# A change to a kernel

A Trainium2 kernel in raw Bass. Each change is traced through the code before it is run; then its result is given, and at the end why.

## The inputs

From the reference program:

~~~python
kernel_name = 'mk_flamingo_gated_d2_seqx_r8_f4e8b2'
~~~

The reference program's inputs, by name, type and shape:

~~~text
x: float32 [4, 256, 256]
ctx_2048: float32 [4, 256, 256]
mask_BxS2_bk0: bool [4, 256]
g_xattn: float32 [2]
g_ffn: float32 [2]
L0_ffn_gate_w: float32 [256, 8]
L0_ffn_w1: float32 [8, 256, 896]
L0_ffn_w2: float32 [8, 896, 256]
L0_ffn_w3: float32 [8, 256, 896]
L1_xattn_norm_w: float32 [256]
L1_xattn_wq: float32 [256, 256]
L1_xattn_wk: float32 [256, 256]
L1_xattn_wv: float32 [256, 256]
L1_xattn_wo: float32 [256, 256]
L1_xattn_wg: float32 [256, 256]
L1_ffn_A: float32 [64, 16, 256]
L1_ffn_B: float32 [64, 256, 16]
L1_ffn_W: float32 [256, 256]
L1_ffn_bias: float32 [256]
~~~

## The kernel

This version passes the check below. Parts that the changes do not touch are left out, as marked.

~~~python
from contextlib import ExitStack
import concourse.bass as bass
from concourse import mybir
from concourse.alu_op_type import AluOpType as ALU
ACT = mybir.ActivationFunctionType
F32 = mybir.dt.float32
F32R = mybir.dt.float32r
BF16 = mybir.dt.bfloat16
I32 = mybir.dt.int32
U32 = mybir.dt.uint32
U8 = mybir.dt.uint8
AX_X = mybir.AxisListType.X
RMAX = bass.bass_isa.ReduceOp.max
P = 128
B, S, D = 4, 256, 256
T = B * S // P
TB = S // P
KD = D // P
FP8_MAX, ACT_EPS, W_EPS = 448.0, 1e-4, 1e-6
LN_EPS, RMS_EPS = 1e-5, 1e-6
E_N, M_F, TOPK = 8, 896, 2
MH = M_F // 2
JF = M_F // P
# ... lines 24 to 33 left out
FIRST, OTHERS = range(TB), range(TB, T)
CHUNKS = [range(0, 2), range(2, 4), range(4, 8)]
X2_BANK = [6, 2]
X3_BANK, Q_BANK = [0, 2, 0], [4, 6, 2]
WE = 2 * KD * M_F + JF * D
WP = WE // W_PIECES
RAW, SLOTS_T = 3, 4
# ... lines 41 to 43 left out
NH, HD = 16, 16
ATT_SCALE = HD ** -0.5
HC = 4
NC = NH // HC
NP = NH // 2
Q_PART = (0, 0, 1)
# ... lines 50 to 54 left out
NA, NR, RTOP = 64, 16, 4
AR = NA * NR
JA = AR // P
def column(e, c):
    return 2 * e + c if c < 2 else 2 * E_N + e
# ... lines 60 to 71 stand in the diff
    out = a["out"]
    ctx = ExitStack()
    with ctx:
        def sb(name, shape, dt=F32):
            return ctx.enter_context(nc.sbuf_tensor(name, shape, dt))
        def sem(name):
            return ctx.enter_context(nc.semaphore(name))
# ... lines 79 to 86 left out
        def float32r(name, at, n):
            return nc.alloc_sbuf_tensor_at(name, [P, n], F32R, offset=W_at + 4 * at)
        ident = sb("ident", [P, P])
# ... lines 90 to 103 left out
        psum = [PS[:, i * BANK:(i + 1) * BANK] for i in range(8)]
        psbf = [x.bitcast(BF16) for x in psum]
        at = [0]
# ... lines 107 to 171 left out
        post = {"slots": [0, (RAW - 1) * WE], "last": [(RAW - 1) * WE, RAW * WE], "highs": [RAW * WE, m_next[0]], "beside": [m_next[0], E_N * WE]}
        def room_at(where, n):
            post[where][0] += n
            assert post[where][0] <= post[where][1]
            return post[where][0] - n
        def room(where, n):
            at = room_at(where, n)
# ... lines 179 to 184 stand in the diff
        q_halves = [q_parts[:, j, :].bitcast(F32).rearrange("p (c t) -> p c t", c=KD) for j in range(2)]
        l1_raw_room = room("last", 3 * KD * D)
        x4_r = float32r("x4T_parts", post["last"][0] - 4 * D, 4 * D)
        l1_raw = l1_raw_room.rearrange("p (w t d) -> p w t d", w=3, t=KD)
        wo_wide_room = room("last", KD * NH * 32)
# ... lines 190 to 194 left out
        Qp = float32r("q_packed", f_at, NP * B * S).rearrange("p (h t) -> p h t", h=NP)
        k_at = post["beside"][0]
        room("beside", NP * B * S)
        Kp = float32r("k_packed", k_at, NP * B * S).rearrange("p (h t) -> p h t", h=NP)
        def rows_of(x, i, first, end):
# ... lines 200 to 218 stand in the diff
        attn = [SCR[:, i * NC * S:(i + 1) * NC * S].rearrange("p (c l) -> p c l", c=NC) for i in range(2)]
        assert 2 * NC * S <= T * D
        x3T = SCR[:, T * D:2 * T * D].rearrange("p (k t) -> p k t", k=KD)
        def f_room(at, n):
            return Qp_room[:, at:at + n]
# ... lines 224 to 229 left out
        uT, uT_whole, uT_lo = (x.rearrange("p (j s) -> p j s", j=JA) for x in (uT_flat, uT_whole_flat, uT_lo_flat))
        norm2 = f_room(7 * AR, NA)
        f_top, unrouted = f_room(7 * AR + 64, 8), f_room(7 * AR + 256, NA)
        routes = [f_room(7 * AR + 96 + i * NA, NA) for i in range(2)]
        v_sum = [f_room(7 * AR + 224 + i * NR, NR) for i in range(2)]
# ... lines 235 to 241 stand in the diff
        HALF = NA // 2
        by_row = lambda x: x.rearrange("p (r a) -> p a r", a=NA)
        from_rows = lambda x: x.rearrange("p (a r) -> p a r", r=NR)
        prep_dst = [by_row(aT[:, n // 2, :])[:, (n % 2) * HALF:(n % 2 + 1) * HALF, :] for n in range(4)]
        prep_lo = [by_row(aT_lo[:, n // 2, :])[:, (n % 2) * HALF:(n % 2 + 1) * HALF, :] for n in range(4)]
        prep_view = [from_rows] * 4 + [lambda x: x] * 5
        prep_src.append([w_raw[:, o, k * P:(k + 1) * P] for k in range(KD) for o in range(KD)])
# ... lines 249 to 255 stand in the diff
        rms = small(T)
        root_spare = small(1)
        mx = small(TB * NH).rearrange("p (t h) -> p t h", t=TB)
        mneg = small(TB * NH).rearrange("p (t h) -> p t h", t=TB)
# ... lines 260 to 335 left out
        s_dn = sem("down_step_done")
        s_yTs, s_yp, s_ys = sem("yT_in_sbuf"), sem("y_in_psum"), sem("y_weighed")
        s_ov_index, s_ov_tiles, s_ov_hT, s_ov_hTs, s_ov_steps = (sem(f"overflow_{x}") for x in ("index", "tiles", "hT", "hTs", "steps"))
# ... lines 339 to 346 left out
        s_kv, s_kvc = sem("kv_products_done"), sem("kv_products_copied")
        s_kpart = sem("key_parts_made")
# ... lines 349 to 355 stand in the diff
        s_l1T, s_l1Tc = sem("layer1_weights_transposed"), sem("layer1_transposes_copied")
# ... lines 357 to 363 stand in the diff
        s_spread = sem("spread_made")
        s_sumst, s_sum, s_inv, s_invw = sem("sums_stored"), sem("sums_landed"), sem("inverses_stored"), sem("inverses_spread_in_sbuf")
        s_og = sem("out_gated")
        s_gt, s_gtc = sem("gate_product_done"), sem("gate_done")
        s_prep, s_preph, s_prepc = (sem(f"map_weights_{x}") for x in ("transposed", "high", "low"))
        s_xlo, s_ulo, s_vs = sem("x4T_low_done"), sem("uT_low_done"), sem("routed_sum_done")
        s_biasr, s_uTw = sem("bias_parts_done"), sem("uT_whole_copied")
        s_S, s_mx = sem("scores_done"), sem("score_max_done")
        s_nm, s_nmp, s_nmc, s_nmd = sem("max_parts_done"), sem("max_transposed"), sem("max_copied"), sem("max_rows_landed")
        s_ST, s_pt = sem("scoresT_done"), sem("probs_done")
        s_PV = sem("pv_done")
        s_vw = sem("values_widened")
# ... lines 376 to 384 left out
        def _(sp):
# ... lines 386 to 418 left out
            for e in range(RAW, E_N):
                sp.wait_ge(s_dn, JF * (e - RAW + 1))
# ... lines 421 to 429 left out
            for i in range(2):
                sp.dma_start(rows_of(Kp, i, ROWS_QK, ROWS_S), ROW_d[0:1, :].unsqueeze(1).to_broadcast([1, NP, B * S])).then_inc(s_kp, 16)
                sp.dma_start(rows_of(Kp, i, ROWS_S, ROWS_ST), ROW_d[1:2, :].unsqueeze(1).to_broadcast([2, NP, B * S])).then_inc(s_kp, 16)
            sp.wait_ge(s_dn, JF * (E_N - 2))
# ... lines 434 to 439 stand in the diff
                with sp.Fori(0, NOV) as i:
                    with sp.If(i < n_over):
# ... lines 442 to 452 left out
            for i, tiles in enumerate(CHUNKS):
                t0, t1 = tiles[0], tiles[-1] + 1
# ... lines 455 to 463 stand in the diff
                for n, j in enumerate(Q_PART):
                    for i in range(2):
                        sp.dma_start(rows_of(Qp, i, n * HD, (n + 1) * HD)[:, :, part],
                                     QP_d[j].rearrange("(h i d) t -> i d h t", i=2, d=HD)[i][:, :, part]).then_inc(s_qpk[h], 16)
            def max_rows(b):
                sp.wait_ge(s_nmc, b + 1)
                for j in range(2):
# ... lines 471 to 477 stand in the diff
                             a["L1_ffn_B"][:, j * P:(j + 1) * P, :].rearrange("a p r -> p a r")).then_inc(s_ffb, 16)
            def inverses_through_memory(b):
                sp.wait_ge(s_A, NC * b + NC)
                sp.dma_start(SUM_d.rearrange("(c j) l -> j c l", j=HC), attn[b % 2][HD:P:32, :, :]).then_inc(s_sumst, 16)
                sp.wait_ge(s_sumst, 16 * (b + 1))
                sp.dma_start(sums, SUM_d.rearrange("h (i x) -> (h i) x", x=NH * S // P)).then_inc(s_sum, 16)
                sp.wait_ge(s_r, b + 1)
                sp.dma_start(INV_d.rearrange("h (i x) -> (h i) x", x=NH * S // P), sums).then_inc(s_inv, 16)
                sp.wait_ge(s_inv, 16 * (b + 1))
                for j in range(HC):
# ... lines 488 to 496 stand in the diff
            with sp.Fori(0, T) as t:
                store(t)
            sp.wait_ge(s_out, 16 * T)
        @block.gpsimd
        def _(pool):
# ... lines 502 to 561 left out
            def key_parts(c):
# ... lines 563 to 565 left out
                nc.gpsimd.tensor_tensor(k_low[:, half], k32[:, half], k_high[:, half].bitcast(F32), ALU.subtract).then_inc(s_kpart, 1)
# ... lines 567 to 581 left out
            def widen_values(b):
                nc.gpsimd.tensor_copy(v_wide[:, :, :, 0:HD],
                                      v_rows[:, bass.ds(b * TB * D, TB * D)].rearrange("p (m h d) -> p m h d", m=TB, d=HD)).then_inc(s_vw, 1)
            def prepare():
                pool.wait_ge(s_dn, JF * (E_N - 2))
# ... lines 587 to 591 left out
                nc.gpsimd.affine_select(out=heads, in_=heads, compare_op=ALU.not_equal, fill=1.0,
                                        base=0, pattern=[[-HC, NC], [-1, HC], [0, 32]], channel_multiplier=1).then_inc(s_spread, 1)
# ... lines 594 to 655 left out
            def uT_low(t):
                for h in range(2):
                    pool.wait_ge(s_uTw, 2 * t + h + 1)
                    half = slice(4 * h, 4 * h + 4)
                    nc.gpsimd.tensor_tensor(uT_lo[:, half, :], uT_whole[:, half, :], uT[:, half, :].bitcast(F32), ALU.subtract).then_inc(s_ulo, 1)
# ... lines 661 to 680 left out
        def _(act):
# ... lines 682 to 686 left out
            for n in range(2):
                nc.scalar.activation(kv_wT[:, n, :, :], psum[n].rearrange("p (k c) -> p k c", k=KD), ACT.Copy).then_inc(s_kvTc, 1)
            act.wait_ge(s_kvT, 2)
            for n in range(4):
                nc.scalar.activation(ctxT[:, n // 2, (n % 2) * BANK:(n % 2 + 1) * BANK], psum[2 + n], ACT.Copy).then_inc(s_kvTc, 1)
# ... lines 692 to 695 left out
            for n, bank in enumerate((0, 1, 6, 7)):
                act.wait_ge(s_kv, n + 1)
                nc.scalar.activation(k32[:, n * BANK:(n + 1) * BANK], psum[bank], ACT.Copy).then_inc(s_kvc, 1)
            def split_high(e, n):
                if n == 0:
                    act.wait_ge(s_w[e % RAW], 48 * (e // RAW + 1))
                    if e >= 2:
                        act.wait_ge(s_h3, JF * (e - 1))
                if n == 4 and e >= 2:
                    act.wait_ge(s_dn, JF * (e - 1))
                part = slice(n * WP, (n + 1) * WP)
                nc.scalar.activation(w_hi[e % 2][:, part], wt(e)[:, part], ACT.Copy).then_inc(s_whi, 1)
            act.wait_ge(s_tr, 1)
            for k in range(KD):
                nc.scalar.activation(qxT[:, k, :], psbf[4 + k][:, 0:T * P], ACT.Copy).then_inc(s_trc, 1)
# ... lines 711 to 713 left out
            nc.scalar.activation(qcT[:, 0, :], psbf[2][:, 0:T * P], ACT.Copy).then_inc(s_trc, 1)
# ... lines 715 to 719 left out
            for t in range(T):
                act.wait_ge(s_xa, t + 1)
                for n in range(TB):
                    last = nc.scalar.activation(cs[:, t * D + n * P:t * D + (n + 1) * P], psum[t][:, n * P:(n + 1) * P], ACT.Copy,
                                                scale=coef[:, t, 0, n:n + 1])
                last.then_inc(s_blk, 1)
            root(2, EARLY)
            def copy_values(n):
                act.wait_ge(s_kv, n + 5)
                nc.scalar.activation(v32[:, n * BANK:(n + 1) * BANK], psum[n], ACT.Copy).then_inc(s_kvc, 1)
# ... lines 730 to 733 left out
            for n in range(4):
# ... lines 735 to 737 left out
                nc.scalar.activation(xnT[:, n % 2, (n // 2) * BANK:(n // 2 + 1) * BANK], psum[X2_BANK[n // 2] + n % 2], ACT.Copy).then_inc(s_x2Tc, 1)
# ... lines 739 to 742 left out
            def x_high(e):
                act.wait_ge(s_xTp, e + 1)
                nc.scalar.activation(xT_hi[e % 2], banks(6), ACT.Copy).then_inc(s_xhi, 1)
# ... lines 746 to 750 left out
            def h_high(n):
                act.wait_ge(s_hm, n + 1)
                if n >= SLOTS_T:
                    act.wait_ge(s_dn, n - SLOTS_T + 1)
                nc.scalar.activation(hT_hi[:, n % SLOTS_T, :], h_s[n % 2], ACT.Copy).then_inc(s_hhi, 1)
            def copy_yT(e):
                act.wait_ge(s_dn, JF * (e + 1))
                if e:
                    act.wait_ge(s_yp, e)
                nc.scalar.activation(yT_s[:, :, 0:CAP], banks(4), ACT.Copy).then_inc(s_yTs, 1)
            def weigh_y(e, c):
# ... lines 762 to 765 left out
                nc.scalar.activation(ys[e % 2][0:n, c, :], psum[6 + c // 2][0:n, (c % 2) * D:(c % 2 + 1) * D], ACT.Copy,
                                     scale=slot_gate[0:n, col:col + 1]).then_inc(s_ys, 1)
# ... lines 768 to 791 left out
            with act.If(0 < n_over):
                with act.Fori(0, NOV) as i:
                    with act.If(i < n_over):
                        act.wait_ge(s_xTp, i + E_N + 1)
                        nc.scalar.activation(xoT, psum[6][:, 0:D].rearrange("p (k s) -> p k s", k=KD), ACT.Copy).then_inc(s_xhi, 1)
# ... lines 797 to 800 left out
                        act.wait_ge(s_dn, i + NSTEP + 1)
                        nc.scalar.activation(yo, psum[7][:, 0:D], ACT.Copy, scale=slot_gate[:, bass.ds(i + NCOL, 1)]).then_inc(s_ys, 1)
                act.sem_inc(s_alone, 1)
            nc.scalar.activation(root_spare, eps_ln[:, 0:1], ACT.Sqrt)
# ... lines 805 to 810 stand in the diff
                nc.scalar.activation(rms[:, t], rms[:, t], ACT.Sqrt).then_inc(s_std, 1)
            root(4, FIRST)
            root_rms(5, FIRST)
            for i, tiles in enumerate(CHUNKS):
                at, n = tiles[0] * P, len(tiles) * P
                for k in range(KD):
                    act.wait_ge(s_x3T, 2 * i + k + 1)
                    nc.scalar.activation(x3T[:, k, at:at + n], psum[X3_BANK[i] + k][:, 0:n], ACT.Copy,
                                         scale=nw[:, k:k + 1]).then_inc(s_x3Tc, 1)
# ... lines 820 to 822 left out
                for c in range(KD):
                    act.wait_ge(s_q, 2 * i + c + 1)
                    nc.scalar.activation(q_parts[:, 0, c * B * S + at:c * B * S + at + n], psum[Q_BANK[i] + c][:, 0:n], ACT.Copy, scale=ATT_SCALE).then_inc(s_qh, 1)
# ... lines 826 to 829 left out
            for n in range(2):
                nc.scalar.activation(wo_wT[:, 2 * n:2 * n + 2, :], psum[2 + n].rearrange("p (c o) -> p c o", c=2), ACT.Copy).then_inc(s_l1Tc, 1)
            def copy_x4T(t, u, bank=4, at=0):
                act.wait_ge(s_fT, t + 1)
                if not isinstance(t, int) or t >= 2:
                    act.wait_ge(s_xlo, t - 1)
# ... lines 836 to 844 stand in the diff
                    act.wait_ge(s_ST, g + 1)
                    if hp % 2 == 0 and (not isinstance(b, int) or g >= 4):
                        act.wait_ge(s_PV, b * 4 + hp // 2 - 1)
                    nc.scalar.activation(probs[hp % 4].rearrange("p g m l -> p (g m l)"), PS[:, 2 * BANK:4 * BANK], ACT.Exp).then_inc(s_pt, 1)
                    if hp == 0 and b:
# ... lines 850 to 862 stand in the diff
                    copy_chunk(b, 3, u)
            def copy_chunk(b, c, u):
                act.wait_ge(s_PV, b * 4 + c + 1)
                if c == 0 and (not isinstance(b, int) or b >= 2):
                    act.wait_ge(s_O, b - 1)
                nc.scalar.activation(attn[u][:, c, :], psum[6][:, 0:S], ACT.Copy).then_inc(s_A, 1)
# ... lines 869 to 875 left out
            def copy_uT(t):
                for h in range(2):
# ... lines 878 to 880 left out
                    src = psum[4 + h].rearrange("p (j s) -> p j s", s=P)
                    nc.scalar.activation(uT[:, 4 * h:4 * h + 4, :], src, ACT.Copy).then_inc(s_uTc, 1)
                    nc.scalar.activation(uT_whole[:, 4 * h:4 * h + 4, :], src, ACT.Copy).then_inc(s_uTw, 1)
# ... lines 884 to 904 left out
        def _(v):
# ... lines 906 to 964 left out
            nc.vector.tensor_tensor(qx_bf, xs, mag, ALU.subtract).then_inc(s_qx, 1)
# ... lines 966 to 968 left out
            nc.vector.tensor_tensor(qc_bf, cs, mag_c, ALU.subtract).then_inc(s_qc, 1)
# ... lines 970 to 1023 left out
            nc.vector.tensor_tensor(wtk[:, 0:T], t8[:, :, 1], t8[:, :, 0], ALU.subtract).then_inc(s_dl, 1)
# ... lines 1025 to 1088 left out
            def x_low(e):
                v.wait_ge(s_xhi, e + 1)
                nc.vector.tensor_tensor(xT_lo[e % 2], banks(6), xT_hi[e % 2].bitcast(F32), ALU.subtract).then_inc(s_xlo2, 1)
# ... lines 1092 to 1095 left out
            def h_low(n):
                v.wait_ge(s_hhi, n + 1)
                nc.vector.tensor_tensor(hT_lo[:, n % SLOTS_T, :], h_s[n % 2], hT_hi[:, n % SLOTS_T, :].bitcast(F32), ALU.subtract).then_inc(s_hlo, 1)
# ... lines 1099 to 1117 left out
            with v.If(0 < n_over):
# ... lines 1119 to 1140 left out
                with v.Fori(0, NOV) as i:
                    with v.If(i < n_over):
# ... lines 1143 to 1149 left out
                        nc.vector.tensor_copy(hoT[:, 4:JF, :], psum[5][:, 0:(JF - 4) * P].rearrange("p (j s) -> p j s", s=P)).then_inc(s_ov_hTs, 1)
# ... lines 1151 to 1157 left out
            def both_norms(n, tiles):
                t = slice(tiles[0], tiles[-1] + 1)
# ... lines 1160 to 1165 stand in the diff
            both_norms(5, FIRST)
            normalise(x3n, FIRST).then_inc(s_x3n, 1)
            for i in (1, 2):
                v.wait_ge(s_x2[i], 16)
            variances(OTHERS)
            mean_square(6, OTHERS)
            both_norms(7, OTHERS)
            for tiles in CHUNKS[1:]:
                normalise(x3n, tiles).then_inc(s_x3n, 1)
            for i, tiles in enumerate(CHUNKS):
                at, n = tiles[0] * P, len(tiles) * P
                for c in range(KD):
                    part = slice(c * B * S + at, c * B * S + at + n)
                    v.wait_ge(s_qh, 2 * i + c + 1)
                    nc.vector.scalar_tensor_tensor(q_parts[:, 1, part], psum[Q_BANK[i] + c][:, 0:n], ATT_SCALE, q_parts[:, 0, part].bitcast(F32),
                                                   ALU.mult, ALU.subtract).then_inc(s_qp, 1)
            nc.vector.tensor_copy(ones_part[0:1, :], ones_row[0:1, :])
            link(nc.vector.tensor_copy(bias_parts[0:1, 0:D], bias_row[0:1, :]))
            nc.vector.tensor_tensor(bias_parts[0:1, D:2 * D], bias_row[0:1, :], bias_parts[0:1, 0:D].bitcast(F32), ALU.subtract).then_inc(s_biasr, 1)
            by_head = mx.rearrange("p t (i h) -> p i t h", i=2)
            def max_pair(b, hp):
                if b and hp == 0:
                    v.wait_ge(s_nm, b)
                v.wait_ge(s_S, b * NP + hp + 1)
                at = pair_banks(b, hp)
                nc.vector.tensor_reduce(by_head[:, :, :, hp], PS[:, at * BANK:(at + 2) * BANK].rearrange("p (i t m) -> p i t m", i=2, t=TB),
                                        AX_X, ALU.max).then_inc(s_mx, 1)
            def max_parts(b):
                v.wait_ge(s_mx, b * NP + NP)
                nc.vector.tensor_scalar(mneg, mx, -1.0, NO_KEY, ALU.mult, ALU.min).then_inc(s_nm, 1)
            def max_copy(b):
# ... lines 1197 to 1199 left out
                at = max_bank(b)
                nc.vector.tensor_copy(mT[0:NH, 0, :], psum[at][0:NH, 0:S]).then_inc(chain, 1)
                v.wait_ge(chain, b + 1)
                nc.vector.tensor_tensor(mT[0:NH, 1, :], psum[at][0:NH, 0:S], mT[0:NH, 0, :].bitcast(F32), ALU.subtract).then_inc(s_nmc, 1)
            def invert_sums(b):
                if b < THROUGH_MEMORY:
                    v.wait_ge(s_sum, 16 * (b + 1))
                    raw, done = sums, sums
                else:
                    v.wait_ge(s_D0, b + 1 - THROUGH_MEMORY)
                    raw, done = inv_raw[0:NH, :], inv[0:NH, :]
                nc.vector.tensor_scalar(raw, sums if b < THROUGH_MEMORY else psum[7][0:NH, 0:S], 1.0 / -MASKED, None, ALU.max).then_inc(chain2, 1)
                v.wait_ge(chain2, b + 1)
                nc.vector.reciprocal(done, raw).then_inc(s_r, 1)
            def apply_inverses(b, g, u):
                half = attn[u][:, 2 * g:2 * g + 2, :].rearrange("p c l -> p (c l)")
                if b < THROUGH_MEMORY:
                    v.wait_ge(s_invw, 16 * HC * (b + 1))
                    inverses = inv_wide[:, 2 * g:2 * g + 2, :].rearrange("p c l -> p (c l)")
                else:
                    v.wait_ge(s_rp, 2 * (b - THROUGH_MEMORY) + g + 1)
                    inverses = psum[7]
                nc.vector.tensor_tensor(half, half, inverses, ALU.mult).then_inc(s_an, 1)
            def gate_out(b):
                v.wait_ge(s_O, b + 1)
# ... lines 1225 to 1235 stand in the diff
                nc.vector.tensor_scalar(x4n[u], X[:, bass.ds(t, 1), :].rearrange("p t d -> p (t d)"), mean_of(t), rstd[:, bass.ds(t, 1)],
                                        ALU.subtract, ALU.mult).then_inc(s_xf, 1)
            def mean_of(t):
                return mv[:, bass.ds(t, 1), 0:1].rearrange("p t o -> p (t o)")
# ... lines 1240 to 1273 stand in the diff
            max_copy(0)
            for hp in range(AHEAD):
                max_pair(1, hp)
# ... lines 1277 to 1284 stand in the diff
            FS = 4
            def route(t, u):
# ... lines 1287 to 1336 left out
        def _(pe):
# ... lines 1338 to 1440 left out
            def down(e, j):
# ... lines 1442 to 1456 left out
                last.then_inc(s_dn, 1)
# ... lines 1458 to 1479 left out
            with pe.If(0 < n_over):
# ... lines 1481 to 1483 left out
                with pe.Fori(0, NOV) as i:
                    with pe.If(i < n_over):
# ... lines 1486 to 1506 left out
                        last.then_inc(s_dn, 1)
# ... lines 1508 to 1512 left out
            for n in range(2):
                for k in range(KD):
# ... lines 1515 to 1524 stand in the diff
                    last.then_inc(s_x3T, 1)
                pe.wait_ge(s_x3Tc, 2 * i + 2)
                for c in range(KD):
                    for k in range(KD):
                        last = nc.tensor.matmul(psum[Q_BANK[i] + c][:, 0:n], qg_wT[:, 0, k, c * P:(c + 1) * P], x3T[:, k, at:at + n],
                                                start=(k == 0), stop=(k == KD - 1))
                    last.then_inc(s_q, 1)
            def gate(t):
                for k in range(KD):
                    last = nc.tensor.matmul(psum[4 + t // 2][:, (t % 2) * D:(t % 2 + 1) * D], x3T[:, k, t * P:(t + 1) * P], qg_wT[:, 1, k, :],
                                            start=(k == 0), stop=(k == KD - 1))
                if t % 2:
# ... lines 1537 to 1544 stand in the diff
                    for lt in range(TB):
                        for i in range(2):
                            rows = slice(i * ROW_HALF, i * ROW_HALF + ROWS_S)
                            last = nc.tensor.matmul(psum[at + i][:, lt * S:(lt + 1) * S], Qp[rows, hp, b * S + lt * P:b * S + (lt + 1) * P],
# ... lines 1549 to 1567 left out
            def pv(b, c):
                pe.wait_ge(s_pt, b * 8 + 2 * c + 2)
                if c == 0:
                    pe.wait_ge(s_vw, b + 1)
# ... lines 1572 to 1579 left out
            def gather_sums(b, u):
                pe.wait_ge(s_A, b * 4 + 4)
                if not isinstance(b, int) or b:
                    pe.wait_ge(s_og, b)
                for c in range(NC):
                    last = nc.tensor.matmul(psum[7][0:NH, 0:S], sum_cols[:, c * NH:(c + 1) * NH], attn[u][:, c, :],
                                            start=(c == 0), stop=(c == NC - 1))
                last.then_inc(s_D0, 1)
            def inverse_rows(b, g):
                pe.wait_ge(s_r, b + 1)
                if g:
                    pe.wait_ge(s_an, 2 * b + 1)
                for c in range(2):
                    last = nc.tensor.matmul(psum[7][:, c * S:(c + 1) * S], spread[:, 2 * g + c, :], inv, start=True, stop=True)
                last.then_inc(s_rp, 1)
            def out_product(b, u, lt):
# ... lines 1596 to 1602 stand in the diff
                    last = nc.tensor.matmul(psum[7][:, lt * D:(lt + 1) * D], attn[u][:, c, lt * P:(lt + 1) * P], wo_wT[:, c, :],
# ... lines 1604 to 1619 stand in the diff
                for k in range(KD):
                    last = nc.tensor.transpose(psum[bank][:, at + k * P:at + (k + 1) * P], x4n[u][:, k * P:(k + 1) * P], ident[:, :])
                last.then_inc(s_fT, 1)
            def attention(b, u):
                ahead = b + 1 < B
                for hp in range(8):
# ... lines 1626 to 1667 stand in the diff
                    last = nc.tensor.transpose(psum[2 + c // 2][:, (c % 2) * D + o * P:(c % 2) * D + (o + 1) * P],
                                               wo_wide[:, o, c * HC:(c + 1) * HC, :].rearrange("p h w -> p (h w)"), ident[:, :])
# ... lines 1670 to 1672 left out
            pe.wait_ge(s_qpk[1], 16 * 2 * len(Q_PART))
# ... lines 1674 to 1679 left out
            def vectors(t, u):
                pe.wait_ge(s_fTc, 2 if isinstance(t, int) and t == 0 else t + 1)
                if isinstance(t, int) and t == 0:
                    pe.wait_ge(s_prepc, len(prep_src))
# ... lines 1684 to 1704 left out
            def base(t, u):
# ... lines 1706 to 1713 left out
                acc = psum[6 + u][:, 0:D]
                for h in range(2):
                    nc.tensor.matmul(acc, ones_part[0:1, :], bias_parts[0:1, h * D:(h + 1) * D], start=(h == 0), stop=False)
                for k in range(KD):
                    nc.tensor.matmul(acc, x4T[u][:, k, :], wT[:, k, :], start=False, stop=False)
                    nc.tensor.matmul(acc, x4T[u][:, k, :], wT_lo[:, k, :], start=False, stop=False)
                    nc.tensor.matmul(acc, x4T_lo[u][:, k, :], wT[:, k, :], start=False, stop=False)
            def delta_high(t, u, h):
                pe.wait_ge(s_uTc, 2 * t + h + 1)
# ... lines 1723 to 1729 stand in the diff
                    pe.wait_ge(s_ulo, 2 * t + h + 1)
                    for j in range(4 * h, 4 * h + 4):
                        last = nc.tensor.matmul(acc, uT_lo[:, j, :], bT[:, j, :], start=False, stop=(j == JA - 1))
                last.then_inc(s_D, 1)
            def maps(t, u, ahead=3):
# ... lines 1735 to 1780 left out
~~~

## The check

Each version is built for the chip and then run in the instruction-level simulator with its race detector on. The run must end, and the outputs must be finite and agree with the reference within bounds. A version can fail by a data race, a semaphore race, a deadlock, NaN or inf, wrong values, a read of memory that it has not written, or a refusal by the build. The simulator fills memory that was never written with NaN and refuses most reads of bytes that still belong to an earlier tile.

## Change 1, to the kernel above

~~~diff
--- before.py
+++ after.py
@@ -60,12 +60,16 @@
 def pair_ahead(b, hp):
     return (b + 1, AHEAD + hp) if hp < NP - AHEAD else (b + 2, hp - AHEAD)
 def pair_banks(b, hp):
-    return 4 * (hp % 2) if b else 0
+    return (4 if b else 2) * (hp % 2)
 def max_bank(b):
     return 7 if b else 0
-THROUGH_MEMORY = 2
+THROUGH_MEMORY = 3
+MAPS_EARLY = 4
+MAP_STEPS = {(B - 2, 5): 4, (B - 2, 6): 5, (B - 2, 7): 6, (B - 1, 1): 7, (B - 1, 2): 8}
 def score_groups(b, hp):
-    return 3 if b == 0 or hp in (1, 3, 5) else 1
+    return (3, 2 + hp % 2, 2 - hp % 2)[b]
+def map_bank(n):
+    return 2 * (n < MAPS_EARLY) + n % 2
 def bc(ap, n):
     return ap.unsqueeze(2).to_broadcast([ap.shape[0], ap.shape[1], n])
 def flamingo(nc, a):
@@ -179,6 +183,8 @@
             return W[:, at:at + n]
         def room_r(where, name, n):
             return float32r(name, room_at(where, n), n)
+        probs_w = room("highs", 4 * 1024)
+        a_raw = probs_w[:, 0:JA * D].rearrange("p (j d) -> p j d", j=JA)
         q_at = post["highs"][0]
         q_parts_room = room("highs", 2 * KD * B * S)
         q_parts = float32r("q_parts", q_at, 2 * KD * B * S).rearrange("p (j n) -> p j n", j=2)
@@ -200,19 +206,19 @@
             return x[i * ROW_HALF + first:i * ROW_HALF + end].bitcast(F32)
         v_wide = room("beside", TB * NH * 32).rearrange("p (m h w) -> p m h w", m=TB, h=NH)
         v_rows = room("last", T * D)
-        bT_lo = float32r("bT_low", post["last"][0] - T * D, T * D).rearrange("p (j d) -> p j d", j=JA)
-        probs_w = room("highs", 4 * 1024)
-        wT_lo = float32r("wT_low", E_N * WE + 2 * T * D, KD * D).rearrange("p (k n) -> p k n", k=KD)
+        bT_lo = [float32r(name, at, JA // 2 * D).rearrange("p (j d) -> p j d", j=JA // 2)
+                 for name, at in (("bT_low_first", E_N * WE + T * D + NC * S), ("bT_low_second", post["last"][0] - T * D))]
+        wT_lo = float32r("wT_low", q_at + KD * AR + 2 * KD * D, KD * D).rearrange("p (k n) -> p k n", k=KD)
         probs = [probs_w[:, i * 1024:(i + 1) * 1024].rearrange("p (g m l) -> p g m l", g=2, m=TB) for i in range(4)]
         gate_s = room("slots", T * D)
         misc_room = room_r("beside", "bias_parts", 2 * D + P)
         inv_raw, inv = room("slots", S), room("last", S)
         spread = room("last", NC * P).rearrange("p (c m) -> p c m", c=NC)
         o_tmp = room("highs", TB * D)
-        a_raw = room("highs", JA * D).rearrange("p (j d) -> p j d", j=JA)
         b_raw = q_parts_room[:, 0:KD * AR].rearrange("p (j n) -> p j n", j=KD)
         w_raw = q_parts_room[:, KD * AR:KD * AR + KD * D].rearrange("p (t d) -> p t d", t=KD)
         aT = room_r("highs", "aT_high", KD * AR).rearrange("p (k n) -> p k n", k=KD)
+        aT_lo = room_r("highs", "aT_low", KD * AR).rearrange("p (k n) -> p k n", k=KD)
         bT = room_r("highs", "bT_high", JA * D).rearrange("p (j d) -> p j d", j=JA)
         wT = float32r("wT_high", q_at + KD * AR + KD * D, KD * D).rearrange("p (k n) -> p k n", k=KD)
         x3n = SCR[:, 0:T * D]
@@ -235,7 +241,6 @@
         mT = float32r("max_rows", E_N * WE + 2 * T * D, 2 * S).rearrange("p (j l) -> p j l", j=2)
         inv_wide = SCR[:, T * D:T * D + NC * S].rearrange("p (c l) -> p c l", c=NC)
         sums = small(NH * S // P)
-        aT_lo = float32r("aT_low", E_N * WE + T * D, KD * AR).rearrange("p (k n) -> p k n", k=KD)
         bias_parts, ones_part = misc_room[:, 0:2 * D], misc_room[:, 2 * D:2 * D + P]
         assert AR == B * S and 7 * AR + 256 + NA * RTOP <= NP * B * S
         prep_src = [[a_raw[:, (n % 2) * 4 + j, (n // 2) * P:(n // 2 + 1) * P] for j in range(4)] for n in range(4)]
@@ -249,7 +254,7 @@
         prep_dst.append(wT.rearrange("p k n -> p (k n)"))
         prep_src += [[b_raw[:, o, j * P:(j + 1) * P] for j in (2 * n, 2 * n + 1) for o in range(KD)] for n in range(JA // 2)]
         prep_lo.append(wT_lo.rearrange("p k n -> p (k n)"))
-        prep_lo += [bT_lo[:, 2 * n:2 * n + 2, :].rearrange("p j d -> p (j d)") for n in range(JA // 2)]
+        prep_lo += [bT_lo[n // 2][:, 2 * (n % 2):2 * (n % 2) + 2, :].rearrange("p j d -> p (j d)") for n in range(JA // 2)]
         prep_scale = [1.0] * 5 + [1.0 / RTOP ** 2] * 4
         prep_dst += [bT[:, 2 * n:2 * n + 2, :].rearrange("p j d -> p (j d)") for n in range(JA // 2)]
         nw = small(KD)
@@ -349,7 +354,7 @@
         s_maskrow = sem("mask_row_made")
         s_kvst, s_kpst = sem("values_and_rows_stored"), sem("key_parts_stored")
         s_prew = sem("layer1_weights_landed")
-        s_ffw = sem("ffn1_weights_landed")
+        s_ffa, s_ffw = sem("ffn1_A_landed"), sem("ffn1_W_landed")
         s_kp = sem("keys_packed")
         s_vr = sem("values_landed")
         s_wop = sem("wo_widened")
@@ -357,7 +362,7 @@
         s_x3n = sem("x3n_done")
         s_x3T, s_x3Tc = sem("x3n_transposed"), sem("x3n_transposes_copied")
         s_q, s_qh, s_qp = sem("q_done"), sem("q_high_done"), sem("q_parts_done")
-        s_qst, s_qpk = ([sem(f"{x}{h}") for h in range(2)] for x in ("q_parts_stored", "q_packed"))
+        s_qst, s_qpk = ([sem(f"{x}{h}") for h in range(len(CHUNKS))] for x in ("q_parts_stored", "q_packed"))
         s_last = sem("last_tile_added")
         s_ffb = sem("ffn1_B_landed")
         s_A, s_D0, s_r, s_rp, s_an = (sem(x) for x in ("pv_copied", "sums_gathered", "sums_inverted", "inverses_spread", "halves_normalised"))
@@ -434,6 +439,8 @@
             for n, w in enumerate(("L1_xattn_wq", "L1_xattn_wg", "L1_xattn_wo")):
                 sp.dma_start(l1_raw[:, n, :, :], a[w].rearrange("(t p) d -> p t d", p=P)).then_inc(s_prew, 16)
             sp.dma_start(v_rows.rearrange("p (t d) -> p t d", d=D), V_d.rearrange("(t p) d -> p t d", p=P)).then_inc(s_vr, 16)
+            sp.wait_ge(s_dn, JF * (E_N - 1))
+            sp.dma_start(a_raw, a["L1_ffn_A"].rearrange("a r d -> (a r) d").rearrange("(j p) d -> p j d", p=P)).then_inc(s_ffa, 16)
             sp.wait_ge(s_eid, 1)
             n_over = sp.value_load(over_i[0:1, 0:1], min_val=0, max_val=NOV)
             with sp.If(0 < n_over):
@@ -455,9 +462,9 @@
                 sp.dma_start(X[:, t0:t1, :], ACC_d[t0 * P:t1 * P, :].rearrange("(t p) d -> p t d", p=P)).then_inc(s_x2[i], 16)
             for i in range(2):
                 sp.dma_start(rows_of(Qp, i, ROWS_QK, ROWS_S), ROW_d[1:2, :].unsqueeze(1).to_broadcast([1, NP, B * S])).then_inc(s_kp, 16)
-            for h, (tiles, made) in enumerate(((FIRST, 2), (OTHERS, 6))):
+            for h, tiles in enumerate(CHUNKS):
                 part = slice(tiles[0] * P, (tiles[-1] + 1) * P)
-                sp.wait_ge(s_qp, made)
+                sp.wait_ge(s_qp, KD * (h + 1))
                 for j in range(2):
                     sp.dma_start(QP_d[j].rearrange("(c p) t -> p c t", p=P)[:, :, part], q_halves[j][:, :, part]).then_inc(s_qst[h], 16)
                 sp.wait_ge(s_qst[h], 32)
@@ -471,7 +478,6 @@
                     for i in range(2):
                         sp.dma_start(rows_of(Qp, i, ROWS_S + j, ROWS_S + j + 1)[:, :, bass.ds(b * S, S)], mT[i * NP:(i + 1) * NP, j, :].bitcast(F32)).then_inc(s_nmd, 16)
             max_rows(0)
-            sp.dma_start(a_raw, a["L1_ffn_A"].rearrange("a r d -> (a r) d").rearrange("(j p) d -> p j d", p=P)).then_inc(s_ffw, 16)
             sp.dma_start(w_raw, a["L1_ffn_W"].rearrange("(t p) d -> p t d", p=P)).then_inc(s_ffw, 16)
             for j in range(KD):
                 sp.dma_start(b_raw[:, j, :].rearrange("p (a r) -> p a r", r=NR),
@@ -488,9 +494,10 @@
                     sp.dma_start(inv_wide[j * 32:(j + 1) * 32, :, :],
                                  INV_d.rearrange("(c j) l -> j c l", j=HC)[j:j + 1, :, :].to_broadcast([32, NC, S])).then_inc(s_invw, 16)
             for b in range(1, B):
-                if 0 <= b - 2 < THROUGH_MEMORY:
+                if b >= 2:
                     inverses_through_memory(b - 2)
                 max_rows(b)
+            inverses_through_memory(B - 2)
             def store(t):
                 sp.wait_ge(s_fin, t + 1)
                 sp.dma_start(out.rearrange("b s d -> (b s) d")[bass.ds(t * P, P), :], X[:, bass.ds(t, 1), :].rearrange("p t d -> p (t d)")).then_inc(s_out, 16)
@@ -805,6 +812,11 @@
             act.wait_ge(s_l1T, 1)
             for n in range(2):
                 nc.scalar.activation(qg_wT[:, n, :, :], psum[n].rearrange("p (k c) -> p k c", k=KD), ACT.Copy).then_inc(s_l1Tc, 1)
+            def map_weights(n):
+                act.wait_ge(s_prep, n + 1)
+                nc.scalar.activation(prep_dst[n], prep_view[n](psum[map_bank(n)]), ACT.Copy, scale=prep_scale[n]).then_inc(s_preph, 1)
+            for n in range(MAPS_EARLY):
+                map_weights(n)
             def root_rms(n, tiles):
                 t = slice(tiles[0], tiles[-1] + 1)
                 act.wait_ge(s_var, n)
@@ -836,9 +848,6 @@
                 src = psum[bank][:, at:at + D].rearrange("p (k s) -> p k s", k=KD)
                 nc.scalar.activation(x4T_whole[u], src, ACT.Copy)
                 nc.scalar.activation(x4T[u], src, ACT.Copy).then_inc(s_fTc, 1)
-            def map_weights(n):
-                act.wait_ge(s_prep, n + 1)
-                nc.scalar.activation(prep_dst[n], prep_view[n](psum[n % 2]), ACT.Copy, scale=prep_scale[n]).then_inc(s_preph, 1)
             def exps(b, u):
                 for hp in range(NH // 2):
                     g = b * 8 + hp
@@ -850,13 +859,11 @@
                         copy_chunk(b - 1, 3, 1 - u)
                     if hp % 2 == 0 and hp:
                         copy_chunk(b, hp // 2 - 1, u)
-                    if isinstance(b, int) and b == B - 1 and hp < len(prep_dst) - 2:
-                        map_weights(hp)
-                    if isinstance(b, int) and b == B - 1 and hp == 4:
+                    if (b, hp) in MAP_STEPS:
+                        map_weights(MAP_STEPS[b, hp])
+                    if b == B - 1 and hp == 5:
                         root(8, EARLY)
-                if isinstance(b, int) and b == B - 1:
-                    for n in range(len(prep_dst) - 2, len(prep_dst)):
-                        map_weights(n)
+                if b == B - 1:
                     act.wait_ge(s_fT, 2)
                     copy_x4T(0, 0, 1, 0)
                     copy_x4T(1, 1, 1, D)
@@ -1160,6 +1167,13 @@
                 v.wait_ge(s_std, n)
                 link(nc.vector.reciprocal(rms[:, t], rms[:, t]))
                 link(nc.vector.tensor_tensor(rstd[:, t], rstd[:, t], rms[:, t], ALU.mult))
+            def map_weights(n):
+                if n == len(prep_dst) - JA // 4:
+                    v.wait_ge(s_vw, B)
+                v.wait_ge(s_preph, n + 1)
+                nc.vector.scalar_tensor_tensor(prep_lo[n], prep_view[n](psum[map_bank(n)]), prep_scale[n], prep_dst[n].bitcast(F32), ALU.mult, ALU.subtract).then_inc(s_prepc, 1)
+            for n in range(MAPS_EARLY):
+                map_weights(n)
             v.wait_ge(s_x2[0], 16)
             variances(FIRST)
             mean_square(4, FIRST)
@@ -1225,11 +1239,6 @@
                 if not isinstance(b, int) or b:
                     v.wait_ge(s_oe, b)
                 nc.vector.scalar_tensor_tensor(o_tmp, psum[7], tg[:, 1:2], gate_s[:, bass.ds(b * TB * D, TB * D)], ALU.mult, ALU.mult).then_inc(s_og, 1)
-            def map_weights(n):
-                if n == len(prep_dst) - JA // 2:
-                    v.wait_ge(s_vw, B)
-                v.wait_ge(s_preph, n + 1)
-                nc.vector.scalar_tensor_tensor(prep_lo[n], prep_view[n](psum[n % 2]), prep_scale[n], prep_dst[n].bitcast(F32), ALU.mult, ALU.subtract).then_inc(s_prepc, 1)
             def norm_tile(t, u):
                 if not isinstance(t, int) or t >= 2:
                     v.wait_ge(s_fT, t - 1)
@@ -1240,34 +1249,28 @@
             def attention(b, u):
                 ahead = b + 1 < B
                 for hp in range(8):
-                    if b >= 2 and hp == 1:
+                    if (b, hp) in ((2, 4), (3, 2)):
                         gate_out(b - 2)
-                    if ahead and b and hp == 3:
+                    if b and hp == 3:
                         invert_sums(b - 1)
                     if pair_ahead(b, hp)[0] < B:
                         max_pair(*pair_ahead(b, hp))
-                    if not ahead and hp == 2:
-                        invert_sums(b - 1)
-                    if not ahead and hp in (5, 6):
-                        apply_inverses(b - 1, hp - 5, 1 - u)
-                    if ahead and b and hp == 6:
-                        apply_inverses(b - 1, 0, 1 - u)
-                        apply_inverses(b - 1, 1, 1 - u)
                     if ahead and hp == AHEAD - 1:
                         max_parts(b + 1)
                     if ahead and hp == AHEAD:
                         max_copy(b + 1)
-                    if not ahead and hp < len(prep_dst) - 2:
-                        map_weights(hp)
-                    if not ahead and hp == 7:
-                        gate_out(b - 1)
-                    if not ahead and hp == 2:
+                    if (b, hp) in MAP_STEPS:
+                        map_weights(MAP_STEPS[b, hp])
+                    if b == B - 1 and hp == 4:
                         v.wait_ge(s_oe, B // 2)
                         variances(EARLY)
-                    if not ahead and hp == 6:
+                    if b == B - 1 and hp == 6:
                         invert_std(8, EARLY)
                         norm_tile(0, 0)
                         norm_tile(1, 1)
+                    if b and hp == 7:
+                        apply_inverses(b - 1, 0, 1 - u)
+                        apply_inverses(b - 1, 1, 1 - u)
             for hp in range(NP):
                 max_pair(0, hp)
             max_parts(0)
@@ -1277,8 +1280,7 @@
             v.wait_ge(s_spread, 1)
             for b in range(B):
                 attention(b, b % 2)
-            for n in range(len(prep_dst) - 2, len(prep_dst)):
-                map_weights(n)
+            gate_out(B - 2)
             invert_sums(B - 1)
             apply_inverses(B - 1, 0, 1)
             apply_inverses(B - 1, 1, 1)
@@ -1515,10 +1517,26 @@
                     for c in range(KD):
                         last = nc.tensor.transpose(psum[n][:, k * D + c * P:k * D + (c + 1) * P], l1_raw[:, n, c, k * P:(k + 1) * P], ident[:, :])
             last.then_inc(s_l1T, 1)
+            def map_weights(n):
+                if n == 0:
+                    pe.wait_ge(s_ffa, 16)
+                if n == MAPS_EARLY:
+                    pe.wait_ge(s_mx, NP * B)
+                    pe.wait_ge(s_ffw, 16)
+                    pe.wait_ge(s_ffb, 32)
+                if n >= 2:
+                    pe.wait_ge(s_prepc, n - 1)
+                for j, src in enumerate(prep_src[n]):
+                    last = nc.tensor.transpose(psum[map_bank(n)][:, j * P:(j + 1) * P], src, ident[:, :])
+                last.then_inc(s_prep, 1)
+            for n in range(MAPS_EARLY):
+                map_weights(n)
             pe.wait_ge(s_l1Tc, 2)
             for i, tiles in enumerate(CHUNKS):
                 at, n = tiles[0] * P, len(tiles) * P
                 pe.wait_ge(s_x3n, i + 1)
+                if i == 1:
+                    pe.wait_ge(s_prepc, MAPS_EARLY)
                 for k in range(KD):
                     for t, tt in enumerate(tiles):
                         last = nc.tensor.transpose(psum[X3_BANK[i] + k][:, t * P:(t + 1) * P], x3n[:, tt * D + k * P:tt * D + (k + 1) * P], ident[:, :])
@@ -1537,8 +1555,8 @@
                     last.then_inc(s_gt, 1)
             def scores(b, hp, groups=1):
                 g, at = b * NP + hp, pair_banks(b, hp)
-                if g:
-                    pe.wait_ge(s_mx, g if b == 0 or g == NP else g - 1)
+                if g >= 2:
+                    pe.wait_ge(s_mx, g - 1)
                 if b == 1 and hp == 0:
                     pe.wait_ge(s_nmc, 1)
                 for again in range(groups):
@@ -1596,7 +1614,7 @@
                 if lt == 0:
                     pe.wait_ge(s_an, 2 * b + 2)
                     if b < THROUGH_MEMORY:
-                        pe.wait_ge(s_nmc, b + 3)
+                        pe.wait_ge(s_nmc, min(b + 3, B))
                     if b:
                         pe.wait_ge(s_og, b)
                 for c in range(NC):
@@ -1604,16 +1622,6 @@
                                             start=(c == 0), stop=(c == NC - 1))
                 if lt == TB - 1:
                     last.then_inc(s_O, 1)
-            def map_weights(n):
-                if n == 0:
-                    pe.wait_ge(s_nmc, B)
-                    pe.wait_ge(s_ffw, 32)
-                    pe.wait_ge(s_ffb, 32)
-                if n >= 2:
-                    pe.wait_ge(s_prepc, n - 1)
-                for j, src in enumerate(prep_src[n]):
-                    last = nc.tensor.transpose(psum[n % 2][:, j * P:(j + 1) * P], src, ident[:, :])
-                last.then_inc(s_prep, 1)
             def transpose_x4(t, u, bank=4, at=0):
                 pe.wait_ge(s_xf, t + 1)
                 pe.sem_inc(s_alone, 1)
@@ -1626,42 +1634,34 @@
                     if hp == 0:
                         pe.wait_ge(s_nmd, 64 * (b + 1))
                     scores_T(b, hp)
+                    if pair_ahead(b, hp) == (2, 0):
+                        pe.wait_ge(s_qpk[2], 16 * 2 * len(Q_PART))
                     if b and hp == 0:
                         pv(b - 1, 3)
-                    if b >= 2 and hp == 0:
-                        out_product(b - 2, u, 1)
                     if hp and hp % 2 == 0:
                         pv(b, hp // 2 - 1)
-                    if not ahead and hp == 2:
-                        gather_sums(b - 1, 1 - u)
-                    if not ahead and hp in (4, 5):
-                        inverse_rows(b - 1, hp - 4)
+                    if (b, hp) in ((2, 1), (2, 3), (3, 0), (3, 1)):
+                        out_product(b - 2, u, hp // (4 - b))
                     if pair_ahead(b, hp)[0] < B:
                         scores(*pair_ahead(b, hp), score_groups(b, hp))
                     if ahead and hp == AHEAD:
                         max_transposes(b + 1)
-                    if not ahead and hp in (6, 7):
-                        out_product(b - 1, 1 - u, hp - 6)
-                    if ahead and b and hp == 7:
-                        out_product(b - 1, 1 - u, 0)
-                    if not ahead and hp < len(prep_src) - 2:
-                        map_weights(hp)
+                    if (b, hp) in MAP_STEPS:
+                        map_weights(MAP_STEPS[b, hp])
                 if not ahead:
-                    for n in range(len(prep_src) - 2, len(prep_src)):
-                        map_weights(n)
-                    pe.wait_ge(s_prepc, len(prep_src) - 1)
                     transpose_x4(0, 0, 1, 0)
                     transpose_x4(1, 1, 1, D)
                     pv(b, 3)
+                    for lt in range(TB):
+                        out_product(b - 1, 1 - u, lt)
             pe.wait_ge(s_kp, 16 * (2 * len(K_PART) + 6))
             pe.wait_ge(s_qpk[0], 16 * 2 * len(Q_PART))
             for hp in range(NP):
                 scores(0, hp)
                 if hp == 0:
-                    pe.wait_ge(s_qp, 4)
+                    pe.wait_ge(s_qp, KD * len(CHUNKS))
                 gate(hp)
             max_transposes(0)
-            pe.wait_ge(s_qp, 6)
             pe.wait_ge(s_wop, 1)
             for c in range(NC):
                 for o in range(KD):
@@ -1723,7 +1723,7 @@
                 acc = psum[6 + u][:, 0:D]
                 for j in range(4 * h, 4 * h + 4):
                     nc.tensor.matmul(acc, uT[:, j, :], bT[:, j, :], start=False, stop=False)
-                    nc.tensor.matmul(acc, uT[:, j, :], bT_lo[:, j, :], start=False, stop=False)
+                    nc.tensor.matmul(acc, uT[:, j, :], bT_lo[j // 4][:, j % 4, :], start=False, stop=False)
             def delta_low(t, u):
                 acc = psum[6 + u][:, 0:D]
                 for h in range(2):
~~~

### Trace

1. The diff in order.
- Helpers: `pair_banks` for b=0 becomes banks 0-1 and 2-3. `THROUGH_MEMORY` becomes 3. `MAPS_EARLY`, `MAP_STEPS` and `map_bank` are new. `score_groups` becomes a table.
- Rooms: `probs_w` moves to the start of "highs" with `a_raw` aliased on it. `aT_lo` enters "highs". `bT_lo` splits in two. `wT_lo` moves into the q_parts region.
- Semaphores: `s_ffa` is new, and `s_qst`/`s_qpk` get three each.
- SP: `a_raw` loads early, q parts go by chunk, and `inverses_through_memory` also serves b=2.
- ACT and DVE: maps 0-3 run before attention, the rest at `MAP_STEPS`. `gate_out`, `invert_sums` and `apply_inverses` move.
- PE: maps and out products move, and several waits are removed or altered.

2. Space. "highs" loses `a_raw`, 8*256 = 2048 floats, and gains `aT_lo`, 2*1024 = 2048, so its total is unchanged. `wT_lo` sits at q_at+2048+1024 and ends at 3584 of 4096, after `w_raw` (2048-2560) and `wT` (2560-3072). First `bT_lo` is scratch 3072-4096, beyond `attn` (0-2048) and `inv_wide` (2048-3072), and before `mT` (4096). Of the rooms whose place is printed, it shares bytes only with `x3T`, whose PE reads precede map 5 in PE order.

3. Can the second `bT_lo`, on `v_rows`, be written too soon? It is first written by map 7. The DVE tests `n == len(prep_dst) - JA // 4`, which is 9-2 = 7, and waits `s_vw` for 4. The widening of batch 3 needs no later DVE step, since pv(2,3) is issued at PE step (3,0).

4. Early `a_raw`: SP waits `s_dn` for JF*7, so expert 6, which uses `w_hi[0]`, is finished. The load takes 2048 floats at RAW*WE, less than WE = 5376. Where `w_hi[0]` lies and what the overflow path touches are left out. ACT writes `probs` there only after map 3, which waited for the fourth transpose group.

5. Early maps use banks 2,3,2,3. Map 2 waits `s_prepc` 1 and map 3 waits 2, so each bank was read by ACT and then DVE. Chunk 0 transposes use banks 0-1 and its q banks 4-5. Chunk 1 uses 2-3 behind `s_prepc` 4. `aT` and `aT_lo` are written only after PE transposes that complete after all expert matmuls, as the TensorE page of the Trainium skill says matmuls complete in program order.

6. Scores. Pair 1 of batch 0 writes banks 2-3, where q chunk 2 lay. PE waits `s_qp` for 6 right after pair 0, so those reads have ended. For g>=2 the wait is g-1: g=2 needs 1, g=8 needs 7 (pair 6, banks 0-1), g=9 needs 8. Pair 8 also waits `s_nmc` 1 for bank 0. The wo transposes in banks 2-3 need pair 7 reduced. They follow `max_transposes(0)`, whose input comes from `max_parts(0)`, which waits `s_mx` 8; its own wait line is left out.

7. Q chunks: chunk i gives two `s_qp` increments, so SP waits 2, 4, 6. `s_qpk[1]` covers batch 1 and `s_qpk[2]` batches 2 and 3. `pair_ahead`'s two branches imply AHEAD = 4, so (2,0) is issued at (0,4), just after the new wait on `s_qpk[2]`.

8. Late maps. Map 4 at (2,5) waits `s_mx` 32. The last scores, (3,7), are issued at (2,3), and the DVE reduces them at (2,3) too. Hence no cycle, and banks 0-1 are free. `w_raw` and `b_raw` are awaited by `s_ffw` 16 and `s_ffb` 32, matching one and two DMAs. The removed `s_prepc` 8 guarded bank 1 for `transpose_x4`. That now waits `s_xf`, raised by the DVE at (3,6), behind map 7's read on the strict FIFO.

9. Inverses. For b=1, `inv_wide` is rewritten after `s_r` 2. The DVE raises that at (2,3), after its apply of batch 0 at (1,7). For b=2, `s_r` 3 comes from (3,3), after (2,7). The applies waited `s_invw`, so `INV_d` is also free. Batch 3 uses `s_D0` 1 and `s_rp` 1, 2: the indices subtract 3, and one gather is issued.

10. Deadlock. ACT at (2,2) calls `copy_chunk(2,0)`, waiting `s_O` 1, given by `out_product(0,·,1)` at PE (2,3). PE needs exp(2,2) for that, which ACT issues before the copy. At (3,2) ACT waits `s_O` 2, from PE (3,0) and (3,1), which need `s_an` 4 from DVE (2,7). DVE needs SP's inverses(1), needing `s_A` 8 from ACT (2,0). SP serves them before `max_rows(3)`, whose rows are needed only at (3,0). inverses(2) follows with `s_A` 12 from ACT (3,0), and the DVE wants it at (3,3). Everything drains.

11. Bank 7. `out_product(0)` runs at PE (2,1) and (2,3), behind `s_nmc` 3. `gate_out(0)` reads bank 7 at DVE (2,4). `max_transposes(3)` writes bank 7 at PE (2,4). Does anything order that read before this write? `max_parts(3)` is at DVE (2,3), before `gate_out(0)`, so `s_nm` 4 no longer implies `s_og` 1; in the old order, `gate_out(0)` at (2,1), it did. The other waits at PE (2,4) are on `s_pt` and on pv copies, which imply only `s_O` 1. The order therefore needs an `s_og` wait inside `max_transposes`. Its body is left out, so neither presence nor absence can be shown. Neighbouring users of bank 7 (`gather_sums`, `out_product`) do carry explicit `s_og` waits.

12. The rest of bank 7: out product 1 at (3,0) waits `s_an` 4, `s_nmc` 4, `s_og` 1. Out product 2 after pv(3,3) waits `s_an` 6, `min(5,4)` = 4 and `s_og` 2, given at DVE (3,2). gather 3 waits `s_og` 3, from `gate_out(B - 2)` ahead of `invert_sums(3)`. These close.

13. Statistics: `variances(EARLY)` at (3,4) waits `s_oe` 2, and both gate outs precede it. ACT's root at (3,5) and the DVE's inversion at (3,6) follow.

14. Weighing: no printed line yields a certain fault. The riskiest new access is the maximum transpose of batch 3 into bank 7 beside `gate_out(0)`, which rests on an unprinted wait; if missing, a data race would come first. Among the printed accesses, the riskiest is the second `bT_lo` over `v_rows`, closed by `v.wait_ge(s_vw, B)`. The forecast is a pass, with moderate confidence.

Verdict before the run: it passes the check (chance of passing: 62 in 100).

### Result

The version passed the check. It also gave the right result on a Trainium2 chip.

## Why change 1 passed

A near version failed with a data race:

~~~text
RaceCondition: Single-core race (core 0)
READ(q_packed_64) without proper synchronization with prior op WRITE(q_packed_64) that updates q_packed2 to 16, but this READ only waited on q_packed2 >= 0. The prior op is SDMA packets on HWDGE queue of SP (qSPDynamicHW) engines 0,1,2,3,4,5,6,7,8,9,10,11,12,13,14,15 (#81 on engine 0).
Prior Instruction I-236 :  SP DMACopy wait:S[q_parts_stored2]>=32 out=[dt.float32@q_packed_64_set+512:[[8192, 16], [1024, 8], [1, 512]]] in=[dt.float32@query_parts_set+512:[[1024, 16], [32768, 8], [1, 512]]] queue=qSPDynamicHW mode=Copy oob_is_err=True cce_op=AluOpType.bypass single_packet=False ant_dge_precooked=True  update:S[q_packed2]+=16
[cut]
~~~

From that version to this one:

~~~diff
--- before.py
+++ after.py
@@ -1635,5 +1635,5 @@
                         pe.wait_ge(s_nmd, 64 * (b + 1))
                     scores_T(b, hp)
-                    if b == 1 and hp == 0:
+                    if pair_ahead(b, hp) == (2, 0):
                         pe.wait_ge(s_qpk[2], 16 * 2 * len(Q_PART))
                     if b and hp == 0:
~~~

The fragile place is the first read of batch 2 queries. `CHUNKS[2]` is `range(4, 8)`, so batches 2 and 3 are packed by SP under `s_qpk[2]`, in `len(Q_PART)` * 2 = 6 DMAs of 16, full count 96. With NP = 8, the two branches of `pair_ahead` join without a gap only for AHEAD = 4, so `scores(2, 0)` is issued inside attention step (0, 4). PE runs `if pair_ahead(b, hp) == (2, 0):` and `pe.wait_ge(s_qpk[2], 16 * 2 * len(Q_PART))` earlier in that same step, and pairs (2, 1) onward follow it on the queue.

The near version tested `b == 1 and hp == 0`. Its wait came after `scores(2, 0)` to `scores(2, 3)`, issued at (0, 4) to (0, 7). The message fits: the write is a copy into `q_packed_64` that waited on `q_parts_stored2`, at offset 512 with 512 columns, exactly batches 2 and 3, and the read "only waited on q_packed2 >= 0". The reading instruction is cut from the message; it is likely a matmul of `scores(2, 0)`.

The deciding rule, in the Trainium skill's DMA page, is that only the full semaphore count means all data landed; in the near version the first reads of batch 2 queries came before the wait on `s_qpk[2]`, and nothing else ordered them.

The trace in hindsight. The forecast was right. Step 7 decided it: it placed `scores(2, 0)` at (0, 4), "just after the new wait on `s_qpk[2]`", where the near version fails. Step 7's AHEAD = 4 is inferred, not printed. Step 11 left one doubt, bank 7 between `gate_out(0)` and `max_transposes(3)`; it rests on a body left out, as does part of step 6 and the `w_hi` location in step 4. The simulator's race detector accepted this version, so some order exists there in the built program, though the printed lines do not name it. The correct chip result does not by itself prove that order.

To carry over. When a packed buffer gets one semaphore per chunk and its reads are issued ahead of their batch, place each chunk's wait by the step that issues the first read, found through the look-ahead function, not by the batch's own step.
